# A change to a kernel

A Trainium2 kernel in Tile. Each change is traced through the code before it is run; then its result is given, and at the end why.

## The inputs

The reference program's inputs, by name, type and shape:

~~~text
L0_attn_hidden_states: float32 [1, 1024, 512]
L0_attn_wq: float32 [512, 6144]
L0_attn_wkv: float32 [512, 8256]
L0_attn_wo: float32 [4096, 512]
L0_ffn_W_gate: float32 [512, 8]
L0_ffn_b_gate: float32 [8]
L0_ffn_W_e: float32 [8, 512, 512]
L0_ffn_b_e: float32 [8, 512]
L1_attn_in_proj_w: float32 [10304, 512]
L1_attn_conv_weight: float32 [6144, 4]
L1_attn_conv_bias: float32 [6144]
L1_attn_dt_bias: float32 [64]
L1_attn_A_log: float32 [64]
L1_attn_D: float32 [64]
L1_attn_norm_weight: float32 [4096]
L1_attn_out_proj_w: float32 [512, 4096]
L1_ffn_W_up: float32 [512, 512]
L1_ffn_gate_w: float32 [4, 512]
L1_ffn_expert_bias: float32 [4]
L1_ffn_lora_A: float32 [4, 8, 512]
L1_ffn_lora_B: float32 [4, 512, 8]
~~~

## The kernel

This version passes the check below.

~~~python
from contextlib import ExitStack
import concourse.bass as bass
import concourse.tile as tile
from concourse import mybir
from concourse.masks import (
    make_causal_mask,
    make_identity,
    make_lower_triangular,
    make_upper_triangular,
)
from concourse._compat import with_exitstack
F32 = mybir.dt.float32
AF = mybir.ActivationFunctionType
ALU = mybir.AluOpType
AX = mybir.AxisListType
PSUM = bass.MemoryType.PSUM
P = 128
S = 1024
D = 512
NT = S // P
KT = D // P
EPS = 1e-5
AH = 32
ADN = 128
ADQ = 192
HG = 4
NE = 8
NE1 = 4
RANK = 8
MH = 64
MP = 64
MN = 128
MG = 8
MI = MH * MP
HPG = MH // MG
NCH = S // P
@with_exitstack
def macaron_kernel(
    ctx: ExitStack,
    tc: tile.TileContext,
    x_in: bass.AP,
    wq: bass.AP,
    wkv: bass.AP,
    wo: bass.AP,
    w_gate: bass.AP,
    b_gate: bass.AP,
    w_e: bass.AP,
    b_e: bass.AP,
    in_wt: bass.AP,
    conv_p: bass.AP,
    dt_bias: bass.AP,
    a_log: bass.AP,
    d_skip: bass.AP,
    norm_w: bass.AP,
    out_wt: bass.AP,
    up_wt: bass.AP,
    lora_gate_t: bass.AP,
    exp_bias: bass.AP,
    lora_b: bass.AP,
    out: bass.AP,
):
    nc = tc.nc
    const = ctx.enter_context(tc.tile_pool(name="const", bufs=1))
    wpool = ctx.enter_context(tc.tile_pool(name="wpool", bufs=4))
    lnp = ctx.enter_context(tc.tile_pool(name="lnp", bufs=2))
    pbig = ctx.enter_context(tc.tile_pool(name="pbig", bufs=2, space=PSUM))
    psml = ctx.enter_context(tc.tile_pool(name="psml", bufs=4, space=PSUM))
    x = const.tile([P, NT, D], F32, tag="x", name="x")
    hT = const.tile([P, KT, S], F32, tag="hT", name="hT")
    x_src = x_in.rearrange("(t p) d -> p t d", p=P)
    for t in range(NT):
        nc.sync.dma_start(x[:, t, :], x_src[:, t, :])
    ident = const.tile([P, P], F32, tag="ident", name="ident")
    make_identity(nc, ident)
    neg_half = const.tile([P, 1], F32, tag="neg_half", name="neg_half")
    nc.gpsimd.memset(neg_half, -0.5)
    upper = const.tile([P, P], F32, tag="upper", name="upper")
    make_upper_triangular(nc, upper, val=1.0, diag=True)
    after = const.tile([P, P], F32, tag="after", name="after")
    make_lower_triangular(nc, after, val=1.0, diag=False)
    ones = const.tile([P, P], F32, tag="ones", name="ones")
    nc.gpsimd.memset(ones, 1.0)
    causal = const.tile([P, P], F32, tag="causal", name="causal")
    make_causal_mask(nc, causal, mask_val=-1e30)
    rank8 = const.tile([P, NE], F32, tag="rank8", name="rank8")
    for e in range(NE):
        nc.gpsimd.memset(rank8[:, e : e + 1], float(NE - e))
    gate_w = const.tile([P, KT, NE], F32, tag="gate_w", name="gate_w")
    nc.scalar.dma_start(gate_w, w_gate.rearrange("(k p) e -> p k e", p=P))
    gate_b = const.tile([P, NE], F32, tag="gate_b", name="gate_b")
    nc.scalar.dma_start(gate_b, b_gate.partition_broadcast(P))
    lg_w = const.tile([P, KT, NE1 * RANK + NE1], F32, tag="lg_w", name="lg_w")
    nc.scalar.dma_start(lg_w, lora_gate_t.rearrange("(k p) c -> p k c", p=P))
    lb_w = const.tile([NE1 * RANK, D], F32, tag="lb_w", name="lb_w")
    nc.scalar.dma_start(lb_w, lora_b)
    ebias = const.tile([P, NE1], F32, tag="ebias", name="ebias")
    nc.scalar.dma_start(ebias, exp_bias.partition_broadcast(P))
    def weights(src, name):
        w = wpool.tile([P, KT, D], F32, tag="w", name=name)
        nc.sync.dma_start(w, src.rearrange("(k p) c -> p k c", p=P))
        return w
    def rsqrt(dst, src, scale, eps, n):
        nc.vector.tensor_scalar(dst, src, scale, eps, ALU.mult, ALU.add)
        nc.gpsimd.tensor_tensor(dst, dst, neg_half.to_broadcast([P, n]), ALU.pow)
    def transposes(src, n):
        ps = psml.tile([P, 512], F32, tag="ps", name="ps_tr")
        for i in range(n):
            nc.tensor.transpose(ps[:, i * P : (i + 1) * P], src(i), ident)
        return ps
    def layernorm():
        for t in range(NT):
            st = lnp.tile([P, 6], F32, tag="st", name="ln_st")
            nc.vector.bn_stats(st, x[:, t, :])
            mv = lnp.tile([P, 2], F32, tag="mv", name="ln_mv")
            nc.vector.bn_aggr(mv, st)
            rs = lnp.tile([P, 1], F32, tag="rs", name="ln_rs")
            rsqrt(rs, mv[:, 1:2], 1.0, EPS, 1)
            xn = lnp.tile([P, D], F32, tag="xn", name="ln_xn")
            nc.vector.tensor_scalar(xn, x[:, t, :], mv[:, 0:1], rs, ALU.subtract, ALU.mult)
            ps = transposes(lambda i: xn[:, i * P : (i + 1) * P], KT)
            nc.scalar.copy(
                hT[:, :, t * P : (t + 1) * P], ps.rearrange("p (k c) -> p k c", k=KT)
            )
    def first_of_max(pool, lg, n, tag):
        rk = rank8[:, NE - n : NE].unsqueeze(1).to_broadcast([P, NT, n])
        m = pool.tile([P, NT], F32, tag=f"{tag}m", name=f"{tag}_m")
        nc.vector.tensor_reduce(m, lg, AX.X, ALU.max)
        eq = pool.tile([P, NT, n], F32, tag=f"{tag}eq", name=f"{tag}_eq")
        nc.vector.tensor_tensor(
            eq, lg, m.unsqueeze(2).to_broadcast([P, NT, n]), ALU.is_equal
        )
        nc.vector.tensor_tensor(eq, eq, rk, ALU.mult)
        first = pool.tile([P, NT], F32, tag=f"{tag}f", name=f"{tag}_f")
        nc.vector.tensor_reduce(first, eq, AX.X, ALU.max)
        sel = pool.tile([P, NT, n], F32, tag=f"{tag}sel", name=f"{tag}_sel")
        nc.vector.tensor_tensor(
            sel, rk, first.unsqueeze(2).to_broadcast([P, NT, n]), ALU.is_equal
        )
        return sel
    def project(ps, cols, w, c0, n, t0):
        for k in range(KT):
            nc.tensor.matmul(
                ps[:, cols : cols + n],
                lhsT=w[:, k, c0 : c0 + P],
                rhs=hT[:, k, t0 : t0 + n],
                start=(k == 0),
                stop=(k == KT - 1),
            )
    def tokens_times(ps, t, w, n, last=True):
        for k in range(KT):
            nc.tensor.matmul(
                ps[:, :n],
                lhsT=hT[:, k, t * P : (t + 1) * P],
                rhs=w[:, k, :n],
                start=(k == 0),
                stop=(last and k == KT - 1),
            )
    def expert_ffn(tag):
        layernorm()
        with tc.tile_pool(name=f"{tag}r", bufs=1) as rp, tc.tile_pool(
            name=f"{tag}w", bufs=3
        ) as wk:
            lg = rp.tile([P, NT, NE], F32, tag="lg", name="lg")
            for t in range(NT):
                ps = psml.tile([P, 512], F32, tag="ps", name="ps_gate")
                tokens_times(ps, t, gate_w, NE)
                nc.vector.tensor_tensor(lg[:, t, :], ps[:, :NE], gate_b, ALU.add)
            sel1 = first_of_max(rp, lg, NE, "a")
            rest = rp.tile([P, NT, NE], F32, tag="rest", name="rest")
            nc.vector.scalar_tensor_tensor(rest, sel1, -3e38, lg, ALU.mult, ALU.add)
            sel2 = first_of_max(rp, rest, NE, "b")
            coef = rp.tile([P, NT, NE], F32, tag="coef", name="coef")
            nc.vector.tensor_tensor(coef, sel1, sel2, ALU.add)
            nc.vector.tensor_scalar(coef, coef, 0.25, None, ALU.mult)
            for e in range(NE):
                w = weights(w_e[e], "w_e")
                be = wk.tile([P, D], F32, tag="be", name="be")
                nc.sync.dma_start(be, b_e[e].partition_broadcast(P))
                for t in range(NT):
                    ps = psml.tile([P, 512], F32, tag="ps", name="ps_e")
                    tokens_times(ps, t, w, D)
                    y = wk.tile([P, D], F32, tag="y", name="y_e")
                    nc.vector.tensor_tensor(y, ps, be, ALU.add)
                    nc.scalar.activation(y, y, AF.Relu, scale=coef[:, t, e : e + 1])
                    nc.gpsimd.tensor_tensor(x[:, t, :], x[:, t, :], y, ALU.add)
    def lora_ffn(tag, store):
        layernorm()
        nz = NE1 * RANK
        with tc.tile_pool(name=f"{tag}r", bufs=1) as rp, tc.tile_pool(
            name=f"{tag}w", bufs=3
        ) as wk:
            w = weights(up_wt, "w_up")
            zl = rp.tile([P, NT, nz + NE1], F32, tag="zl", name="zl")
            for t in range(NT):
                ps = psml.tile([P, 512], F32, tag="ps", name="ps_z")
                tokens_times(ps, t, lg_w, nz + NE1)
                nc.scalar.copy(zl[:, t, :], ps[:, : nz + NE1])
            lg = rp.tile([P, NT, NE1], F32, tag="lg", name="lg1")
            nc.vector.tensor_tensor(
                lg, zl[:, :, nz:], ebias.unsqueeze(1).to_broadcast([P, NT, NE1]), ALU.add
            )
            sel = first_of_max(rp, lg, NE1, "a")
            zm = rp.tile([P, NT, NE1, RANK], F32, tag="zm", name="zm")
            nc.vector.tensor_tensor(
                zm,
                zl[:, :, :nz].rearrange("p t (e r) -> p t e r", r=RANK),
                sel.unsqueeze(3).to_broadcast([P, NT, NE1, RANK]),
                ALU.mult,
            )
            def finish(t, ps):
                pz = psml.tile([P, 512], F32, tag="ps", name="ps_zt")
                nc.tensor.transpose(
                    pz[:nz, :P], zm[:, t, :, :].rearrange("p e r -> p (e r)"), ident
                )
                zt = wk.tile([nz, P], F32, tag="zt", name="zt")
                nc.vector.tensor_copy(zt, pz[:nz, :P])
                nc.tensor.matmul(ps, lhsT=zt, rhs=lb_w, start=False, stop=True)
                nc.vector.scalar_tensor_tensor(
                    x[:, t, :], ps, 0.5, x[:, t, :], ALU.mult, ALU.add
                )
                if store:
                    nc.sync.dma_start(out[t * P : (t + 1) * P, :], x[:, t, :])
            pending = []
            for t in range(NT):
                ps = psml.tile([P, 512], F32, tag="ps", name="ps_up")
                tokens_times(ps, t, w, D, last=False)
                pending.append((t, ps))
                if len(pending) > 2:
                    finish(*pending.pop(0))
            for item in pending:
                finish(*item)
    def attention():
        layernorm()
        scale = float(ADQ) ** -0.5
        wq_h = wq.rearrange("(k p) (h c) -> p k h c", p=P, c=ADQ)
        with tc.tile_pool(name="a_v", bufs=2) as vp, tc.tile_pool(
            name="a_qk", bufs=2
        ) as qkp, tc.tile_pool(name="a_p", bufs=3) as pp, tc.tile_pool(
            name="a_pt", bufs=2
        ) as ptp, tc.tile_pool(name="a_o", bufs=5) as op, tc.tile_pool(
            name="a_s", bufs=6
        ) as sp:
            state = {"pending": []}
            def scores(qT, kT, qt):
                n = (qt + 1) * P
                ps = pbig.tile([P, S], F32, tag="pb", name="ps_s")
                for j in range(0, n, 512):
                    m = min(512, n - j)
                    nc.tensor.matmul(
                        ps[:, j : j + m],
                        lhsT=qT[:, qt * P : (qt + 1) * P],
                        rhs=kT[:, j : j + m],
                        start=True,
                        stop=True,
                    )
                nc.vector.tensor_tensor(
                    ps[:, n - P : n], ps[:, n - P : n], causal, ALU.add
                )
                nm = sp.tile([P, 1], F32, tag="nm", name="nm")
                nc.vector.tensor_reduce(nm, ps[:, :n], AX.X, ALU.max, negate=True)
                pr = pp.tile([P, S], F32, tag="pr", name="pr")
                sm = sp.tile([P, 1], F32, tag="sm", name="sm")
                nc.scalar.activation(pr[:, :n], ps[:, :n], AF.Exp, bias=nm, accum_out=sm)
                nc.vector.reciprocal(sm, sm)
                nc.vector.tensor_scalar(pr[:, :n], pr[:, :n], sm, None, ALU.mult)
                return pr
            def values(v, hh, pT, oT, qg):
                ps = psml.tile([P, 512], F32, tag="ps", name="ps_o")
                last = 4 * qg + 3
                for kb in range(last + 1):
                    lo = max(0, kb * P - qg * 512)
                    nc.tensor.matmul(
                        ps[:, lo:512],
                        lhsT=v[:, kb, hh * P : (hh + 1) * P],
                        rhs=pT[:, kb, lo:512],
                        start=(kb == 0),
                        stop=(kb == last),
                    )
                nc.vector.tensor_copy(oT[:, qg * 512 : (qg + 1) * 512], ps)
            def attend(pr, qt, v, hh, pT, oT, after_head):
                c = (qt % 4) * P
                for j in range(0, qt + 1, 4):
                    nb = min(4, qt + 1 - j)
                    ps = transposes(
                        lambda i: pr[:, (j + i) * P : (j + i + 1) * P], nb
                    )
                    dst = pT[:, j : j + nb, c : c + P]
                    src = ps[:, : nb * P].rearrange("p (b c) -> p b c", c=P)
                    if (qt + j // 4) % 2 == 0:
                        nc.vector.tensor_copy(dst, src)
                    else:
                        nc.scalar.copy(dst, src)
                if qt % 4 == 3:
                    values(v, hh, pT, oT, qt // 4)
                if after_head is not None:
                    after_head()
            def flush(depth):
                while len(state["pending"]) > depth:
                    attend(*state["pending"].pop(0))
            def project_out(w, heads):
                for t in range(NT):
                    ps = psml.tile([P, 512], F32, tag="ps", name="ps_wo")
                    for hh in range(HG):
                        nc.tensor.matmul(
                            ps,
                            lhsT=heads[hh][:, t * P : (t + 1) * P],
                            rhs=w[:, hh, :],
                            start=(hh == 0),
                            stop=(hh == HG - 1),
                        )
                    nc.vector.tensor_tensor(x[:, t, :], x[:, t, :], ps, ALU.add)
            for g in range(AH // HG):
                c0 = g * HG * ADN
                wv = weights(wkv[:, AH * ADN + c0 : AH * ADN + c0 + 512], "w_v")
                wqg = wpool.tile([P, KT, D], F32, tag="w", name="w_q")
                for k in range(KT):
                    nc.sync.dma_start(
                        wqg[:, k, :].rearrange("p (h c) -> p h c", c=ADN),
                        wq_h[:, k, g * HG : (g + 1) * HG, :ADN],
                    )
                wkg = weights(wkv[:, c0 : c0 + 512], "w_k")
                wog = weights(wo[c0 : c0 + 512, :], "w_o")
                v = vp.tile([P, NT, 512], F32, tag="v", name="v")
                for t in range(NT):
                    ps = psml.tile([P, 512], F32, tag="ps", name="ps_v")
                    tokens_times(ps, t, wv, 512)
                    nc.scalar.copy(v[:, t, :], ps)
                heads = []
                for hh in range(HG):
                    qT = qkp.tile([P, S], F32, tag="qT", name="qT")
                    kT = qkp.tile([P, S], F32, tag="kT", name="kT")
                    for w, dst, mul in ((wqg, qT, scale), (wkg, kT, None)):
                        ps = pbig.tile([P, S], F32, tag="pb", name="ps_qk")
                        for half in range(2):
                            project(ps, half * 512, w, hh * P, 512, half * 512)
                        if mul is None:
                            nc.vector.tensor_copy(dst, ps)
                        else:
                            nc.scalar.activation(dst, ps, AF.Copy, scale=mul)
                    oT = op.tile([P, S], F32, tag="oT", name="oT")
                    heads.append(oT)
                    pT = None
                    for qt in range(NT):
                        if qt % 4 == 0:
                            pT = ptp.tile([P, NT, 512], F32, tag="pT", name="pT")
                        pr = scores(qT, kT, qt)
                        done = None
                        if hh == HG - 1 and qt == NT - 1:
                            done = lambda w=wog, hs=heads: project_out(w, hs)
                        state["pending"].append((pr, qt, v, hh, pT, oT, done))
                        flush(1)
            flush(0)
    def mamba():
        layernorm()
        with ExitStack() as ms:
            mc = ms.enter_context(tc.tile_pool(name="m_c", bufs=1))
            conv = mc.tile([P, (MI + 2 * MG * MN) // P, 5], F32, tag="conv", name="conv")
            nc.scalar.dma_start(conv, conv_p)
            dsk = mc.tile([P, MH], F32, tag="dsk", name="dsk")
            nc.scalar.dma_start(dsk, d_skip.partition_broadcast(P))
            dtp = mc.tile([P, NCH, MH], F32, tag="dtp", name="dtp")
            ecum = mc.tile([P, NCH, MH], F32, tag="ecum", name="ecum")
            erev = mc.tile([P, NCH, MH], F32, tag="erev", name="erev")
            etot = mc.tile([P, NCH, MH], F32, tag="etot", name="etot")
            dta = mc.tile([P, NCH, MH], F32, tag="dta", name="dta")
            with tc.tile_pool(name="m_dt", bufs=1) as dp:
                w_dt = dp.tile([P, KT, MH], F32, tag="w_dt", name="w_dt")
                nc.scalar.dma_start(
                    w_dt,
                    in_wt[:, 2 * MI + 2 * MG * MN :].rearrange("(k p) h -> p k h", p=P),
                )
                dtb = dp.tile([P, MH], F32, tag="dtb", name="dtb")
                nc.scalar.dma_start(dtb, dt_bias.partition_broadcast(P))
                av = dp.tile([P, MH], F32, tag="av", name="av")
                nc.scalar.dma_start(av, a_log.partition_broadcast(P))
                nc.scalar.activation(av, av, AF.Exp)
                nc.vector.tensor_scalar(av, av, -1.0, None, ALU.mult)
                full = [P, NCH, MH]
                z = dp.tile(full, F32, tag="z", name="dt_z")
                for c in range(NCH):
                    ps = psml.tile([P, 512], F32, tag="ps", name="ps_dt")
                    tokens_times(ps, c, w_dt, MH)
                    nc.vector.tensor_tensor(z[:, c, :], ps[:, :MH], dtb, ALU.add)
                ez = dp.tile(full, F32, tag="ez", name="dt_e")
                nc.vector.scalar_tensor_tensor(ez, z, -1.0, z, ALU.mult, ALU.min)
                nc.scalar.activation(ez, ez, AF.Exp)
                u = dp.tile(full, F32, tag="u", name="dt_u")
                nc.vector.tensor_scalar(u, ez, 1.0, None, ALU.add)
                lnu = dp.tile(full, F32, tag="lnu", name="dt_ln")
                nc.scalar.activation(lnu, u, AF.Ln)
                nc.vector.tensor_scalar(u, u, -1.0, None, ALU.add)
                flat = dp.tile(full, F32, tag="flat", name="dt_flat")
                nc.vector.tensor_scalar(flat, u, 0.0, None, ALU.is_equal)
                nc.vector.tensor_tensor(lnu, lnu, flat, ALU.add)
                nc.vector.tensor_tensor(u, u, flat, ALU.add)
                nc.vector.reciprocal(u, u)
                nc.vector.tensor_tensor(lnu, lnu, u, ALU.mult)
                nc.vector.tensor_tensor(lnu, lnu, ez, ALU.mult)
                nc.vector.scalar_tensor_tensor(dtp, z, 0.0, lnu, ALU.max, ALU.add)
                nc.vector.tensor_tensor(
                    dta, dtp, av.unsqueeze(1).to_broadcast(full), ALU.mult
                )
                nc.vector.tensor_scalar(dta, dta, -1e30, None, ALU.max)
                for lhs, dst in ((upper, ecum), (after, erev), (ones, etot)):
                    ps = psml.tile([P, 512], F32, tag="ps", name="ps_cum")
                    nc.tensor.matmul(
                        ps,
                        lhsT=lhs,
                        rhs=dta.rearrange("p c h -> p (c h)"),
                        start=True,
                        stop=True,
                    )
                    nc.scalar.activation(
                        dst.rearrange("p c h -> p (c h)"), ps, AF.Exp
                    )
            bcp = ms.enter_context(tc.tile_pool(name="m_bc", bufs=2))
            bp = ms.enter_context(tc.tile_pool(name="m_b", bufs=1))
            xtp = ms.enter_context(tc.tile_pool(name="m_xt", bufs=10))
            sgp = ms.enter_context(tc.tile_pool(name="m_sg", bufs=9))
            w2 = ms.enter_context(tc.tile_pool(name="m_w2", bufs=2))
            ep = ms.enter_context(tc.tile_pool(name="m_e", bufs=4))
            heads = [P, HPG, MP]
            def conv_silu(ps, ct, dst):
                nc.scalar.activation(
                    dst, ps, AF.Identity, bias=conv[:, ct, 4:5], scale=conv[:, ct, 3:4]
                )
                for s in (1, 2, 3):
                    nc.vector.scalar_tensor_tensor(
                        dst[:, s:],
                        ps[:, : S - s],
                        conv[:, ct, 3 - s : 4 - s],
                        dst[:, s:],
                        ALU.mult,
                        ALU.add,
                    )
                nc.scalar.activation(dst, dst, AF.Silu)
            def to_tokens(src, put):
                for c0 in (0, 4):
                    ps = transposes(
                        lambda i: src[:, (c0 + i) * P : (c0 + i + 1) * P], 4
                    )
                    put(c0, ps)
            for g in range(MG):
                w_x = weights(in_wt[:, MI + g * 512 : MI + (g + 1) * 512], "w_x")
                w_bc = wpool.tile([P, KT, D], F32, tag="w", name="w_bc")
                for i in range(2):
                    b0 = 2 * MI + i * MG * MN + g * MN
                    nc.sync.dma_start(
                        w_bc[:, :, i * P : (i + 1) * P],
                        in_wt[:, b0 : b0 + P].rearrange("(k p) c -> p k c", p=P),
                    )
                w_g = weights(in_wt[:, g * 512 : (g + 1) * 512], "w_g")
                w_o = weights(out_wt[g * 512 : (g + 1) * 512, :], "w_out")
                nw = w2.tile([P, D], F32, tag="nw", name="nw")
                nc.sync.dma_start(nw, norm_w[g * 512 : (g + 1) * 512].partition_broadcast(P))
                bT = bp.tile([P, S], F32, tag="bT", name="bT")
                cT = bcp.tile([P, S], F32, tag="cT", name="cT")
                btok = bcp.tile([P, NCH, P], F32, tag="btok", name="btok")
                xtok = [xtp.tile([P, D], F32, tag="xtok", name="xtok") for _ in range(NCH)]
                def put_b(c0, ps):
                    nc.vector.tensor_copy(
                        btok[:, c0 : c0 + 4, :].rearrange("p c n -> p (c n)"), ps
                    )
                def put_x(i):
                    def put(c0, ps):
                        for j in range(4):
                            dst = xtok[c0 + j][:, i * P : (i + 1) * P]
                            if j % 2:
                                nc.vector.tensor_copy(dst, ps[:, j * P : (j + 1) * P])
                            else:
                                nc.scalar.copy(dst, ps[:, j * P : (j + 1) * P])
                    return put
                later = None
                for i in range(6):
                    ps = pbig.tile([P, S], F32, tag="pb", name="ps_conv")
                    w, col = (w_bc, i * P) if i < 2 else (w_x, (i - 2) * P)
                    for half in range(2):
                        project(ps, half * 512, w, col, 512, half * 512)
                    if i == 0:
                        dst, ct, put = bT, MI // P + g, put_b
                    elif i == 1:
                        dst, ct, put = cT, MI // P + MG + g, None
                    else:
                        dst = w2.tile([P, S], F32, tag="xc", name="xc")
                        ct, put = 4 * g + i - 2, put_x(i - 2)
                    conv_silu(ps, ct, dst)
                    if later is not None:
                        to_tokens(*later)
                    later = (dst, put) if put is not None else None
                sg = []
                for c in range(NCH):
                    ps = psml.tile([P, 512], F32, tag="ps", name="ps_g")
                    tokens_times(ps, c, w_g, 512)
                    sgc = sgp.tile([P, D], F32, tag="sg", name="sg")
                    nc.scalar.activation(sgc, ps, AF.Silu)
                    nc.gpsimd.tensor_tensor(sgc, sgc, nw, ALU.mult)
                    sg.append(sgc)
                    if c == 0 and later is not None:
                        to_tokens(*later)
                gt = bcp.tile([P, NCH, P], F32, tag="gt", name="gt")
                for c0 in (0, 4):
                    ps = psml.tile([P, 512], F32, tag="ps", name="ps_bc")
                    for i in range(4):
                        tok = slice((c0 + i) * P, (c0 + i + 1) * P)
                        nc.tensor.matmul(
                            ps[:, i * P : (i + 1) * P],
                            lhsT=bT[:, tok],
                            rhs=cT[:, tok],
                            start=True,
                            stop=True,
                        )
                    nc.vector.tensor_tensor(
                        gt[:, c0 : c0 + 4, :],
                        ps.rearrange("p (c l) -> p c l", l=P),
                        upper.unsqueeze(1).to_broadcast([P, 4, P]),
                        ALU.mult,
                    )
                h0 = g * HPG
                prev = {"state": None}
                def per_head(a, c, h0=h0):
                    return a[:, c, h0 : h0 + HPG].unsqueeze(2).to_broadcast(heads)
                def as_heads(a):
                    return a.rearrange("p (h d) -> p h d", d=MP)
                def decays(c, gt=gt, xtok=xtok, h0=h0, per_head=per_head):
                    es = []
                    for q in range(2):
                        m = w2.tile([P, 4, P], F32, tag="m", name="m_seg")
                        ha = h0 + 4 * q
                        nc.gpsimd.tensor_tensor(
                            m,
                            upper.unsqueeze(1).to_broadcast([P, 4, P]),
                            dta[:, c, ha : ha + 4].unsqueeze(2).to_broadcast([P, 4, P]),
                            ALU.mult,
                        )
                        ps = psml.tile([P, 512], F32, tag="ps", name="ps_seg")
                        nc.tensor.matmul(
                            ps,
                            lhsT=after,
                            rhs=m.rearrange("p h l -> p (h l)"),
                            start=True,
                            stop=True,
                        )
                        e = ep.tile([P, 4, P], F32, tag="e", name="e_seg")
                        nc.scalar.activation(e.rearrange("p h l -> p (h l)"), ps, AF.Exp)
                        nc.vector.tensor_tensor(
                            e, e, gt[:, c, :].unsqueeze(1).to_broadcast([P, 4, P]), ALU.mult
                        )
                        es.append(e)
                    xdt = w2.tile([P, D], F32, tag="xdt", name="xdt")
                    nc.gpsimd.tensor_tensor(
                        as_heads(xdt), as_heads(xtok[c]), per_head(dtp, c), ALU.mult
                    )
                    xw = None
                    if c < NCH - 1:
                        xw = w2.tile([P, D], F32, tag="xw", name="xw")
                        nc.gpsimd.tensor_tensor(
                            as_heads(xw), as_heads(xdt), per_head(erev, c), ALU.mult
                        )
                    xd = w2.tile([P, D], F32, tag="xd", name="xd")
                    nc.gpsimd.tensor_tensor(
                        as_heads(xd),
                        as_heads(xtok[c]),
                        dsk[:, h0 : h0 + HPG].unsqueeze(2).to_broadcast(heads),
                        ALU.mult,
                    )
                    return es, xdt, xw, xd
                def scan(c, es, xdt, xw, xd, cT=cT, btok=btok, sg=sg, prev=prev, per_head=per_head):
                    before = prev["state"]
                    pd = psml.tile([P, 512], F32, tag="ps", name="ps_diag")
                    for h in range(HPG):
                        nc.tensor.matmul(
                            pd[:, h * MP : (h + 1) * MP],
                            lhsT=es[h // 4][:, h % 4, :],
                            rhs=xdt[:, h * MP : (h + 1) * MP],
                            start=True,
                            stop=True,
                        )
                    y = w2.tile([P, D], F32, tag="y", name="y_m")
                    nc.vector.tensor_tensor(y, pd, xd, ALU.add)
                    if before is not None:
                        po = psml.tile([P, 512], F32, tag="ps", name="ps_off")
                        nc.tensor.matmul(
                            po,
                            lhsT=cT[:, c * P : (c + 1) * P],
                            rhs=before,
                            start=True,
                            stop=True,
                        )
                        yo = w2.tile([P, D], F32, tag="yo", name="yo")
                        nc.vector.tensor_tensor(
                            as_heads(yo), as_heads(po), per_head(ecum, c), ALU.mult
                        )
                        nc.vector.tensor_tensor(y, y, yo, ALU.add)
                    if c < NCH - 1:
                        pst = psml.tile([P, 512], F32, tag="ps", name="ps_st")
                        nc.tensor.matmul(pst, lhsT=btok[:, c, :], rhs=xw, start=True, stop=True)
                        st = w2.tile([P, D], F32, tag="state", name="state")
                        if before is None:
                            nc.vector.tensor_copy(st, pst)
                        else:
                            nc.gpsimd.tensor_tensor(
                                as_heads(st), as_heads(before), per_head(etot, c), ALU.mult
                            )
                            nc.vector.tensor_tensor(st, st, pst, ALU.add)
                        prev["state"] = st
                    yn = w2.tile([P, D], F32, tag="yn", name="yn")
                    ss = w2.tile([P, 1], F32, tag="ss", name="ss")
                    nc.scalar.activation(yn, y, AF.Square, accum_out=ss)
                    rsqrt(ss, ss, 1.0 / D, EPS, 1)
                    nc.vector.scalar_tensor_tensor(yn, y, ss, sg[c], ALU.mult, ALU.mult)
                    return c, yn
                def project_out(c, yn, w_o=w_o):
                    ps = transposes(lambda i: yn[:, i * P : (i + 1) * P], 4)
                    yt = w2.tile([P, 4, P], F32, tag="yt", name="yt")
                    nc.scalar.copy(yt.rearrange("p k c -> p (k c)"), ps)
                    po = psml.tile([P, 512], F32, tag="ps", name="ps_out")
                    for k in range(4):
                        nc.tensor.matmul(
                            po, lhsT=yt[:, k, :], rhs=w_o[:, k, :], start=(k == 0), stop=(k == 3)
                        )
                    nc.vector.tensor_tensor(x[:, c, :], x[:, c, :], po, ALU.add)
                ready = decays(0)
                done = None
                for c in range(NCH):
                    nxt = decays(c + 1) if c + 1 < NCH else None
                    now = scan(c, *ready)
                    if done is not None:
                        project_out(*done)
                    ready, done = nxt, now
                project_out(*done)
    expert_ffn("f0")
    attention()
    expert_ffn("f1")
    lora_ffn("f2", False)
    mamba()
    lora_ffn("f3", True)
def kernel(**inputs):
    import numpy as np
    import concourse.bacc as bacc
    from concourse.bass_utils import run_bass_kernel_spmd
    a = {k: np.asarray(v) for k, v in inputs.items()}
    n_conv = (MI + 2 * MG * MN) // P
    conv_p = np.concatenate(
        [a["L1_attn_conv_weight"], a["L1_attn_conv_bias"][:, None]], axis=1
    )
    laid = {
        "x": a["L0_attn_hidden_states"].reshape(S, D),
        "wq": a["L0_attn_wq"],
        "wkv": a["L0_attn_wkv"],
        "wo": a["L0_attn_wo"],
        "w_gate": a["L0_ffn_W_gate"],
        "b_gate": a["L0_ffn_b_gate"],
        "w_e": a["L0_ffn_W_e"],
        "b_e": a["L0_ffn_b_e"],
        "in_wt": a["L1_attn_in_proj_w"].T,
        "conv_p": conv_p.reshape(n_conv, P, 5).transpose(1, 0, 2),
        "dt_bias": a["L1_attn_dt_bias"],
        "a_log": a["L1_attn_A_log"],
        "d_skip": a["L1_attn_D"],
        "norm_w": a["L1_attn_norm_weight"],
        "out_wt": a["L1_attn_out_proj_w"].T,
        "up_wt": a["L1_ffn_W_up"].T,
        "lora_gate_t": np.concatenate(
            [a["L1_ffn_lora_A"].reshape(NE1 * RANK, D), a["L1_ffn_gate_w"]], axis=0
        ).T,
        "exp_bias": a["L1_ffn_expert_bias"],
        "lora_b": a["L1_ffn_lora_B"].transpose(0, 2, 1).reshape(NE1 * RANK, D),
    }
    nc = bacc.Bacc("TRN2", target_bir_lowering=False, num_devices=1)
    arrays, args = {}, []
    for name, value in laid.items():
        value = np.ascontiguousarray(value)
        arrays[f"in_{name}_dram"] = value
        args.append(
            nc.dram_tensor(
                f"in_{name}_dram", value.shape, mybir.dt.from_np(value.dtype), kind="ExternalInput"
            ).ap()
        )
    args.append(nc.dram_tensor("out_0_dram", (S, D), F32, kind="ExternalOutput").ap())
    with tile.TileContext(nc) as tc:
        macaron_kernel(tc, *args)
    r = run_bass_kernel_spmd(nc, [arrays], core_ids=[0])
    return r.results[0]["out_0_dram"].reshape(1, S, D)
~~~

## The check

Each version is built for the chip and then run in the instruction-level simulator with its race detector on. The run must end, and the outputs must be finite and agree with the reference within bounds. A version can fail by a data race, a semaphore race, a deadlock, NaN or inf, wrong values, a read of memory that it has not written, or a refusal by the build. The simulator fills memory that was never written with NaN and refuses most reads of bytes that still belong to an earlier tile. Tile gives a tile its slot at its first write; tiles of one tag take their slots in the order in which the code first writes them, while other ready work may be reordered; a deadlock over slots is found when the kernel is built. The race detector takes semaphore waits and drains, with what follows from them, as order. Queue order serves between TensorE's matmuls and transposes, except in the row-tile case below; on another engine it does not order a compute instruction's write after an earlier compute instruction's read, whatever the distance. It also counts as data races, when nothing orders them, two engines on one PSUM bank and 32-partition quadrant, reads included; two matmuls from different row tiles of one tiling mode into one bank and quadrant; and two Pool instructions in which different Q7 cores both read or both write the same 16 partitions, the cores being counted from each operand's start partition. A wait on an engine's compute instruction covers its earlier compute instructions. Most reads of SBUF or PSUM bytes last written under another tensor's name are refused, padding included.

## Change 1, to the kernel above

~~~diff
--- before.py
+++ after.py
@@ -10,6 +10,8 @@
 )
 from concourse._compat import with_exitstack
 F32 = mybir.dt.float32
+I32 = mybir.dt.int32
+U32 = mybir.dt.uint32
 AF = mybir.ActivationFunctionType
 ALU = mybir.AluOpType
 AX = mybir.AxisListType
@@ -25,6 +27,7 @@
 ADQ = 192
 HG = 4
 NE = 8
+NS = 2 * S // P + NE - 1
 NE1 = 4
 RANK = 8
 MH = 64
@@ -65,6 +68,9 @@
     lnp = ctx.enter_context(tc.tile_pool(name="lnp", bufs=2))
     pbig = ctx.enter_context(tc.tile_pool(name="pbig", bufs=2, space=PSUM))
     psml = ctx.enter_context(tc.tile_pool(name="psml", bufs=4, space=PSUM))
+    dram = ctx.enter_context(tc.tile_pool(name="dram", bufs=1, space=bass.MemoryType.DRAM))
+    rows = dram.tile([S, D], F32, tag="rows", name="rows")
+    outs = dram.tile([NS * P, D], F32, tag="outs", name="outs")
     x = const.tile([P, NT, D], F32, tag="x", name="x")
     hT = const.tile([P, KT, S], F32, tag="hT", name="hT")
     x_src = x_in.rearrange("(t p) d -> p t d", p=P)
@@ -78,6 +84,19 @@
     make_upper_triangular(nc, upper, val=1.0, diag=True)
     after = const.tile([P, P], F32, tag="after", name="after")
     make_lower_triangular(nc, after, val=1.0, diag=False)
+    lanes = const.tile([P, P], F32, tag="lanes", name="lanes")
+    steps = const.tile([P, NS + 1], F32, tag="steps", name="steps")
+    number = const.tile([P, 2 * NT], F32, tag="number", name="number")
+    with tc.tile_pool(name="counts", bufs=1) as cp:
+        counts = cp.tile([P, P], I32, tag="counts", name="counts")
+        nc.gpsimd.iota(counts, pattern=[[1, P]], base=0, channel_multiplier=0)
+        nc.vector.tensor_copy(lanes, counts)
+        nc.vector.tensor_scalar(steps, lanes[:, : NS + 1], float(P), None, ALU.mult)
+        numbers = cp.tile([P, 2, NT], I32, tag="numbers", name="numbers")
+        nc.gpsimd.iota(
+            numbers, pattern=[[0, 2], [P, NT]], base=0, channel_multiplier=1
+        )
+        nc.vector.tensor_copy(number, numbers.rearrange("p i t -> p (i t)"))
     ones = const.tile([P, P], F32, tag="ones", name="ones")
     nc.gpsimd.memset(ones, 1.0)
     causal = const.tile([P, P], F32, tag="causal", name="causal")
@@ -107,7 +126,7 @@
         for i in range(n):
             nc.tensor.transpose(ps[:, i * P : (i + 1) * P], src(i), ident)
         return ps
-    def layernorm():
+    def layernorm(keep=None):
         for t in range(NT):
             st = lnp.tile([P, 6], F32, tag="st", name="ln_st")
             nc.vector.bn_stats(st, x[:, t, :])
@@ -115,7 +134,10 @@
             nc.vector.bn_aggr(mv, st)
             rs = lnp.tile([P, 1], F32, tag="rs", name="ln_rs")
             rsqrt(rs, mv[:, 1:2], 1.0, EPS, 1)
-            xn = lnp.tile([P, D], F32, tag="xn", name="ln_xn")
+            if keep is None:
+                xn = lnp.tile([P, D], F32, tag="xn", name="ln_xn")
+            else:
+                xn = keep[:, t, :]
             nc.vector.tensor_scalar(xn, x[:, t, :], mv[:, 0:1], rs, ALU.subtract, ALU.mult)
             ps = transposes(lambda i: xn[:, i * P : (i + 1) * P], KT)
             nc.scalar.copy(
@@ -156,10 +178,22 @@
                 stop=(last and k == KT - 1),
             )
     def expert_ffn(tag):
-        layernorm()
-        with tc.tile_pool(name=f"{tag}r", bufs=1) as rp, tc.tile_pool(
-            name=f"{tag}w", bufs=3
-        ) as wk:
+        with tc.tile_pool(name=f"{tag}wa", bufs=1) as wap, tc.tile_pool(
+            name=f"{tag}r", bufs=1
+        ) as rp, tc.tile_pool(name=f"{tag}w", bufs=3) as wk:
+            w_all = wap.tile([P, NE, KT, D], F32, tag="w_all", name="w_all")
+            b_all = wap.tile([P, NE, D], F32, tag="b_all", name="b_all")
+            for e in range(NE):
+                nc.sync.dma_start(
+                    w_all[:, e, :, :], w_e[e].rearrange("(k p) c -> p k c", p=P)
+                )
+                nc.sync.dma_start(b_all[:, e, :], b_e[e].partition_broadcast(P))
+            before = rp.tile([P, P], F32, tag="before", name="before")
+            make_upper_triangular(nc, before, val=1.0, diag=False)
+            xn_all = rp.tile([P, NT, D], F32, tag="xn", name="xn_all")
+            layernorm(xn_all)
+            for t in range(NT):
+                nc.sync.dma_start(rows[t * P : (t + 1) * P, :], xn_all[:, t, :])
             lg = rp.tile([P, NT, NE], F32, tag="lg", name="lg")
             for t in range(NT):
                 ps = psml.tile([P, 512], F32, tag="ps", name="ps_gate")
@@ -169,20 +203,162 @@
             rest = rp.tile([P, NT, NE], F32, tag="rest", name="rest")
             nc.vector.scalar_tensor_tensor(rest, sel1, -3e38, lg, ALU.mult, ALU.add)
             sel2 = first_of_max(rp, rest, NE, "b")
-            coef = rp.tile([P, NT, NE], F32, tag="coef", name="coef")
-            nc.vector.tensor_tensor(coef, sel1, sel2, ALU.add)
-            nc.vector.tensor_scalar(coef, coef, 0.25, None, ALU.mult)
-            for e in range(NE):
-                w = weights(w_e[e], "w_e")
-                be = wk.tile([P, D], F32, tag="be", name="be")
-                nc.sync.dma_start(be, b_e[e].partition_broadcast(P))
-                for t in range(NT):
-                    ps = psml.tile([P, 512], F32, tag="ps", name="ps_e")
-                    tokens_times(ps, t, w, D)
-                    y = wk.tile([P, D], F32, tag="y", name="y_e")
-                    nc.vector.tensor_tensor(y, ps, be, ALU.add)
-                    nc.scalar.activation(y, y, AF.Relu, scale=coef[:, t, e : e + 1])
-                    nc.gpsimd.tensor_tensor(x[:, t, :], x[:, t, :], y, ALU.add)
+            sums = rp.tile([P, NT + 1, NE], F32, tag="sums", name="sums")
+            nc.gpsimd.memset(sums[:, 0, :], 0.0)
+            both = rp.tile([P, NT, NE], F32, tag="both", name="both")
+            nc.vector.tensor_tensor(both, sel1, sel2, ALU.add)
+            for t in range(NT):
+                nc.vector.tensor_tensor(
+                    sums[:, t + 1, :], sums[:, t, :], both[:, t, :], ALU.add
+                )
+            ps = psml.tile([P, 512], F32, tag="ps", name="ps_rank")
+            ne = NT * NE
+            nc.tensor.matmul(
+                ps[:, ne : ne + NE], lhsT=ones, rhs=sums[:, NT, :], start=True, stop=True
+            )
+            nc.tensor.matmul(
+                ps[:, :ne],
+                lhsT=ones,
+                rhs=sums[:, :NT, :].rearrange("p t e -> p (t e)"),
+                start=True,
+                stop=False,
+            )
+            nc.tensor.matmul(
+                ps[:, :ne],
+                lhsT=before,
+                rhs=both.rearrange("p t e -> p (t e)"),
+                start=False,
+                stop=True,
+            )
+            more = rp.tile([P, NE, NT], F32, tag="more", name="more")
+            nc.vector.tensor_tensor(
+                more,
+                ps[:, ne : ne + NE].unsqueeze(2).to_broadcast([P, NE, NT]),
+                steps[:, :NT].unsqueeze(1).to_broadcast([P, NE, NT]),
+                ALU.is_gt,
+            )
+            nt = rp.tile([P, NE], F32, tag="nt", name="n_tiles")
+            nc.vector.tensor_reduce(nt, more, AX.X, ALU.add)
+            nc.vector.tensor_scalar(nt, nt, 1.0, None, ALU.max)
+            ends = rp.tile([P, NE], F32, tag="ends", name="ends")
+            nc.vector.tensor_tensor_scan(
+                ends, ones[:, :NE], nt, 0.0, ALU.mult, ALU.add
+            )
+            base = rp.tile([P, NE], F32, tag="base", name="base")
+            nc.vector.tensor_tensor(base, ends, nt, ALU.subtract)
+            at = rp.tile([P, NT, NE], F32, tag="at", name="at")
+            nc.vector.scalar_tensor_tensor(
+                at,
+                base.unsqueeze(1).to_broadcast([P, NT, NE]),
+                float(P),
+                ps[:, :ne].rearrange("p (t e) -> p t e", e=NE),
+                ALU.mult,
+                ALU.add,
+            )
+            slot = []
+            pos = rp.tile([P, 2, NT], F32, tag="pos", name="pos")
+            for i, sel in enumerate((sel1, sel2)):
+                mine = rp.tile([P, NT, NE], F32, tag=f"mine{i}", name="mine")
+                nc.vector.tensor_tensor(mine, at, sel, ALU.mult)
+                nc.vector.tensor_reduce(pos[:, i, :], mine, AX.X, ALU.add)
+                mi = rp.tile([P, NT], U32, tag=f"mi{i}", name="slot_i")
+                nc.vector.tensor_copy(mi, pos[:, i, :])
+                slot.append(mi)
+            n2 = 2 * NT
+            flat = pos.rearrange("p i t -> p (i t)")
+            past = rp.tile([P, n2, NS + 1], F32, tag="past", name="past_s")
+            nc.vector.tensor_tensor(
+                past,
+                flat.unsqueeze(2).to_broadcast([P, n2, NS + 1]),
+                steps.unsqueeze(1).to_broadcast([P, n2, NS + 1]),
+                ALU.is_ge,
+            )
+            inn = rp.tile([P, n2, NS], F32, tag="inn", name="in_s")
+            nc.vector.tensor_tensor(
+                inn, past[:, :, :NS], past[:, :, 1:], ALU.subtract
+            )
+            nc.vector.tensor_tensor(
+                inn, inn, number.unsqueeze(2).to_broadcast([P, n2, NS]), ALU.mult
+            )
+            tile_of = rp.tile([P, n2], F32, tag="tile_of", name="tile_of")
+            nc.vector.tensor_reduce(tile_of, past[:, :, 1:], AX.X, ALU.add)
+            row_of = rp.tile([P, n2], F32, tag="row_of", name="row_of")
+            nc.vector.scalar_tensor_tensor(
+                row_of, tile_of, -float(P), flat, ALU.mult, ALU.add
+            )
+            ps = psml.tile([P, 512], F32, tag="ps", name="ps_slot")
+            for j in range(n2):
+                at_row = wk.tile([P, P], F32, tag="at_row", name="at_row")
+                nc.vector.tensor_scalar(
+                    at_row, lanes, row_of[:, j : j + 1], None, ALU.is_equal
+                )
+                nc.tensor.matmul(
+                    ps[:, :NS],
+                    lhsT=at_row,
+                    rhs=inn[:, j, :],
+                    start=(j == 0),
+                    stop=(j == n2 - 1),
+                )
+            token = rp.tile([P, NS], U32, tag="token", name="token")
+            nc.vector.tensor_copy(token, ps[:, :NS])
+            past = rp.tile([P, NS, NE], F32, tag="past", name="past")
+            nc.vector.tensor_tensor(
+                past,
+                ends.unsqueeze(1).to_broadcast([P, NS, NE]),
+                lanes[:, :NS].unsqueeze(2).to_broadcast([P, NS, NE]),
+                ALU.is_le,
+            )
+            of = rp.tile([P, NS], F32, tag="of", name="of_f")
+            nc.vector.tensor_reduce(of, past, AX.X, ALU.add)
+            nc.vector.tensor_scalar(of, of, float(NE - 1), None, ALU.min)
+            of_i = rp.tile([P, NS], I32, tag="of_i", name="of_i")
+            nc.vector.tensor_copy(of_i, of)
+            for s in range(NS):
+                xs = wk.tile([P, D], F32, tag="xs", name="xs")
+                nc.gpsimd.indirect_dma_start(
+                    out=xs,
+                    out_offset=None,
+                    in_=rows,
+                    in_offset=bass.IndirectOffsetOnAxis(ap=token[:, s : s + 1], axis=0),
+                    bounds_check=S - 1,
+                    oob_is_err=True,
+                )
+                ps = transposes(lambda i: xs[:, i * P : (i + 1) * P], KT)
+                xt = wk.tile([P, KT, P], F32, tag="xt", name="xt_s")
+                nc.scalar.copy(xt.rearrange("p k c -> p (k c)"), ps)
+                low, high = max(0, s - (NS - NE)), min(s, NE - 1)
+                ep = nc.tensor.value_load(of_i[0:1, s : s + 1], min_val=low, max_val=high)
+                ev = nc.vector.value_load(of_i[0:1, s : s + 1], min_val=low, max_val=high)
+                ps = psml.tile([P, 512], F32, tag="ps", name="ps_e")
+                for k in range(KT):
+                    nc.tensor.matmul(
+                        ps,
+                        lhsT=xt[:, k, :],
+                        rhs=w_all[:, bass.ds(ep, 1), k, :].rearrange("p e c -> p (e c)"),
+                        start=(k == 0),
+                        stop=(k == KT - 1),
+                    )
+                y = wk.tile([P, D], F32, tag="y", name="y_e")
+                nc.vector.tensor_tensor(
+                    y,
+                    ps,
+                    b_all[:, bass.ds(ev, 1), :].rearrange("p e c -> p (e c)"),
+                    ALU.add,
+                )
+                nc.scalar.activation(y, y, AF.Relu, scale=0.25)
+                nc.scalar.dma_start(outs[s * P : (s + 1) * P, :], y)
+            for t in range(NT):
+                for i in range(2):
+                    g = wk.tile([P, D], F32, tag=("xs", "y")[i], name="g_e")
+                    nc.gpsimd.indirect_dma_start(
+                        out=g,
+                        out_offset=None,
+                        in_=outs,
+                        in_offset=bass.IndirectOffsetOnAxis(ap=slot[i][:, t : t + 1], axis=0),
+                        bounds_check=NS * P - 1,
+                        oob_is_err=True,
+                    )
+                    nc.vector.tensor_tensor(x[:, t, :], x[:, t, :], g, ALU.add)
     def lora_ffn(tag, store):
         layernorm()
         nz = NE1 * RANK
~~~

### Trace

1. The hunks, in order.
- `I32`, `U32`; `NS` = 2·1024/128 + 8 − 1 = 23.
- DRAM pool: `rows` [1024, 512], `outs` [2944, 512].
- `const` gains `lanes`, `steps` [P, 24], `number` [P, 16], filled from two iotas in pool `counts`.
- `layernorm(keep)` writes `xn` into a slice of `keep`.
- `expert_ffn`: pools `wa`, `r`, `w`; `w_all`, `b_all`, `before`, `xn_all`, stores to `rows`.
- The dense loop becomes ranking (`ps_rank`), slot tables (`ps_slot`), 23 gathered slot tiles with register-selected experts, and a gather back into `x`.

2. SBUF in `expert_ffn`, bytes per partition, small tiles rounded to 32.
- `const`: x 16384, hT 16384, six [P, P] tiles 3072, neg_half 32, rank8 32, gate_w 128, gate_b 32, lg_w 576, lb_w 2048, ebias 32, steps 96, number 64: 38880.
- `wpool` 4 × 8192 = 32768. `lnp` 2 × (2048 + 96) = 4288.
- `wa`: 65536 + 16384 = 81920.
- `wk`: xs, xt, y at 2048, at_row at 512, three each: 19968.
- `rp`: xn 16384, before 512, past 1536, inn 1472, the rest about 4 KiB: about 24000.
The total is about 201800, or 197 KiB, against the 208 KiB or so that the Trainium skill (SBUF — State Buffer) gives as usable. It fits.

Attention and mamba gain only 672 bytes of `const`. Mamba: 38880 + 32768 + 4288, `m_c` about 11456, `m_bc` 24576, `m_b` 4096, `m_xt` 20480, `m_sg` 18432, `m_e` 8192, `m_w2` 2 × (4096 + 10 × 2048 + 32) = 49216. The sum is 212384. That is within 5 KiB of the usable amount, about 212,800, so `m_c` is recounted: conv 48 × 5 × 4 = 960, dsk 256, five × 2048 = 10240, total 11456. The `m_w2` tags of 2048 bytes are nw, m, xdt, xw, xd, y, yo, state, yn, yt: ten. 212384 leaves about 400 bytes. It fits narrowly, provided the released pools `counts` and `m_dt` give their bytes back.

3. `ps_rank` and the written-bits. The first matmul (`start=True`) writes columns 64..71. The second (`start=True, stop=False`) clears the bank's bits and writes 0..63. Does it destroy the totals? The Trainium skill (PSUM — Partial Sum Buffer) states that such a matmul clears bits and leaves data, and the group at 64..71 is already finished. The third (`start=False`) adds onto 0..63, whose bits the second set. The order as written is safe.

4. Rank values. `sums[:, 0]` is memset to 0, and `sums[:, t+1]` adds `both[:, t]`. `ones`ᵀ·`sums[:, t]` counts the tokens of earlier tiles per expert. `before[k, m]` = 1 for k < m, by the same convention as `upper` used as `lhsT` for `ecum`, so it adds the earlier tokens in the tile. The helper's lines are left out. Ranks per expert are distinct, 0..count−1. `sel1` and `sel2` pick different experts since `rest` pushes the first to −3e38, finite.

5. Tiles per expert. `more` compares count > 0, 128, …, 896; a count is at most 1024, so eight steps suffice. `nt` = max(1, ⌈count/128⌉). Can the sum pass 23? With m non-empty experts, Σ⌈c/128⌉ ≤ ⌊(2048 + 127m)/128⌋ = 15 + m, and the empty ones add 8 − m: 23. So `pos` < 2944, inside `bounds_check=NS * P - 1`.

6. Register bounds. `of[s]` counts `ends[e] <= s`, capped at 7. As `nt` ≥ 1, `ends[e]` ≥ e + 1, so `of[s]` ≤ s. As `ends[7]` ≤ 23, `ends[e]` ≤ 16 + e, so `of[s]` ≥ s − 15. s = 0: [0, 0]. s = 16: low 1, and `ends[0]` ≤ 16 gives at least 1. s = 22: [7, 7], and `ends[6]` ≤ 22. The promises hold, and `bass.ds(ep, 1)` stays inside `w_all`.

7. Inverse table. For pos = 300: `past` is 1 at steps 0, 128, 256; `inn` is 1 at s = 2; `tile_of` = 2; `row_of` = 44. `number[p, i, t]` = 128t + p. The 16 matmuls sum `at_row[p, r]`·`inn[p, j, s]` into `ps[r, s]`, one term per used slot, in one group starting at j = 0. Unused slots get 0 and gather row 0 of `rows`, which is written. All values lie in 0..1023.

8. Tag `past` twice in `rp` with `bufs=1`. The second tile needs the slot of `past_s`. The readers of `past_s` are the writes of `inn` and `tile_of`, both earlier on VectorE and independent of the second tile. No cycle forms. `mine0/1` and `mi0/1` have separate tags, so both `slot` tiles stay live.

9. Slots in the loops. `xs`, `xt`, `y`, `at_row` rotate through three slots, each consumed within its trip. `psml` holds two tiles per trip out of four. In the last loop `g` reuses tags `xs` and `y` after trip 22's transposes and store, neither of which depends on `g`. Nothing waits backwards.

10. First reads. `rows` is fully written by eight stores before the first gather; `outs` by 23 stores, all rows, before the last loop. Both are pool tiles, so the gathers are ordered after the stores through the tile's access history, and f1's stores after f0's gathers. `lanes`, `steps`, `number` are written before use. `w_all` and `b_all` are written for all eight experts.

11. Operand legality. GpSimd touches no PSUM. `more`, `at` and the bias add each take one PSUM input. All tensors start at partition 0. The register offset sits on the matmul's moving operand and on a VectorE SBUF read, and PSUM writes stay fp32 and static. The gather is fp32 to fp32, with repeats only on the source side; the Trainium skill (DMA: Bandwidth & Descriptors) forbids repeats on the destination. The `scalar_tensor_tensor` for `at` has 3-D operands of equal shape [128, 8, 8].

12. PSUM readers per bank. `ps_rank`, `ps_slot` and `ps_e` are read by VectorE alone, the transpose tile by ScalarE alone, each after its TensorE writes. No two engines meet on a bank unordered.

13. Values. The old code added relu(0.25·(xn·W_e + b_e)) for the two chosen experts and relu(0) for the rest. The new code computes the same for slot `pos`, whose expert is `of[tile]` because `base[e]` ≤ tile < `ends[e]`. The removed GpSimd add on `x` is replaced by a VectorE add on the same tile, which carries its own dependencies.

14. Weighing. No certain fault was found. The tightest point is mamba's SBUF total, about 400 bytes under the limit by step 2; the builder's handling of `value_load` is not printed. The riskiest new access is `w_all[:, bass.ds(ep, 1), k, :]`, closed by `nt = max(nt, 1.0)` with `NS` = 23 and the `min` to 7. The version is expected to pass, with a build refusal the likeliest alternative.

Verdict before the run: it passes the check (chance of passing: 66 in 100).

### Result

The version passed the check. It also gave the right result on a Trainium2 chip.

## Why change 1 passed

A near version produced NaN or inf:

~~~text
NonfiniteError: rows_72 has 4096 nan elements, 6.25%
~~~

From that version to this one (the hunks that bear on the fault; 2 others are left out):

~~~diff
--- before.py
+++ after.py
@@ -70,5 +70,5 @@
     psml = ctx.enter_context(tc.tile_pool(name="psml", bufs=4, space=PSUM))
     dram = ctx.enter_context(tc.tile_pool(name="dram", bufs=1, space=bass.MemoryType.DRAM))
-    rows = dram.tile([NS * P, D], F32, tag="rows", name="rows")
+    rows = dram.tile([S, D], F32, tag="rows", name="rows")
     outs = dram.tile([NS * P, D], F32, tag="outs", name="outs")
     x = const.tile([P, NT, D], F32, tag="x", name="x")
@@ -184,6 +189,10 @@
                 )
                 nc.sync.dma_start(b_all[:, e, :], b_e[e].partition_broadcast(P))
+            before = rp.tile([P, P], F32, tag="before", name="before")
+            make_upper_triangular(nc, before, val=1.0, diag=False)
             xn_all = rp.tile([P, NT, D], F32, tag="xn", name="xn_all")
             layernorm(xn_all)
+            for t in range(NT):
+                nc.sync.dma_start(rows[t * P : (t + 1) * P, :], xn_all[:, t, :])
             lg = rp.tile([P, NT, NE], F32, tag="lg", name="lg")
             for t in range(NT):
@@ -248,27 +257,54 @@
             )
             slot = []
+            pos = rp.tile([P, 2, NT], F32, tag="pos", name="pos")
             for i, sel in enumerate((sel1, sel2)):
                 mine = rp.tile([P, NT, NE], F32, tag=f"mine{i}", name="mine")
                 nc.vector.tensor_tensor(mine, at, sel, ALU.mult)
-                mf = rp.tile([P, NT], F32, tag=f"mf{i}", name="slot_f")
-                nc.vector.tensor_reduce(mf, mine, AX.X, ALU.add)
+                nc.vector.tensor_reduce(pos[:, i, :], mine, AX.X, ALU.add)
                 mi = rp.tile([P, NT], U32, tag=f"mi{i}", name="slot_i")
-                nc.vector.tensor_copy(mi, mf)
+                nc.vector.tensor_copy(mi, pos[:, i, :])
                 slot.append(mi)
-            for t in range(NT):
-                for i in range(2):
-                    nc.gpsimd.indirect_dma_start(
-                        out=rows,
-                        out_offset=bass.IndirectOffsetOnAxis(ap=slot[i][:, t : t + 1], axis=0),
-                        in_=xn_all[:, t, :],
-                        in_offset=None,
-                        bounds_check=NS * P - 1,
-                        oob_is_err=True,
-                    )
+            n2 = 2 * NT
+            flat = pos.rearrange("p i t -> p (i t)")
+            past = rp.tile([P, n2, NS + 1], F32, tag="past", name="past_s")
+            nc.vector.tensor_tensor(
+                past,
+                flat.unsqueeze(2).to_broadcast([P, n2, NS + 1]),
+                steps.unsqueeze(1).to_broadcast([P, n2, NS + 1]),
+                ALU.is_ge,
+            )
+            inn = rp.tile([P, n2, NS], F32, tag="inn", name="in_s")
+            nc.vector.tensor_tensor(
+                inn, past[:, :, :NS], past[:, :, 1:], ALU.subtract
+            )
+            nc.vector.tensor_tensor(
+                inn, inn, number.unsqueeze(2).to_broadcast([P, n2, NS]), ALU.mult
+            )
+            tile_of = rp.tile([P, n2], F32, tag="tile_of", name="tile_of")
+            nc.vector.tensor_reduce(tile_of, past[:, :, 1:], AX.X, ALU.add)
+            row_of = rp.tile([P, n2], F32, tag="row_of", name="row_of")
+            nc.vector.scalar_tensor_tensor(
+                row_of, tile_of, -float(P), flat, ALU.mult, ALU.add
+            )
+            ps = psml.tile([P, 512], F32, tag="ps", name="ps_slot")
+            for j in range(n2):
+                at_row = wk.tile([P, P], F32, tag="at_row", name="at_row")
+                nc.vector.tensor_scalar(
+                    at_row, lanes, row_of[:, j : j + 1], None, ALU.is_equal
+                )
+                nc.tensor.matmul(
+                    ps[:, :NS],
+                    lhsT=at_row,
+                    rhs=inn[:, j, :],
+                    start=(j == 0),
+                    stop=(j == n2 - 1),
+                )
+            token = rp.tile([P, NS], U32, tag="token", name="token")
+            nc.vector.tensor_copy(token, ps[:, :NS])
             past = rp.tile([P, NS, NE], F32, tag="past", name="past")
             nc.vector.tensor_tensor(
                 past,
                 ends.unsqueeze(1).to_broadcast([P, NS, NE]),
-                order.unsqueeze(2).to_broadcast([P, NS, NE]),
+                lanes[:, :NS].unsqueeze(2).to_broadcast([P, NS, NE]),
                 ALU.is_le,
             )
@@ -280,5 +316,12 @@
             for s in range(NS):
                 xs = wk.tile([P, D], F32, tag="xs", name="xs")
-                nc.sync.dma_start(xs, rows[s * P : (s + 1) * P, :])
+                nc.gpsimd.indirect_dma_start(
+                    out=xs,
+                    out_offset=None,
+                    in_=rows,
+                    in_offset=bass.IndirectOffsetOnAxis(ap=token[:, s : s + 1], axis=0),
+                    bounds_check=S - 1,
+                    oob_is_err=True,
+                )
                 ps = transposes(lambda i: xs[:, i * P : (i + 1) * P], KT)
                 xt = wk.tile([P, KT, P], F32, tag="xt", name="xt_s")
~~~

The weak place is the padding of the slot tiles. There are `NS * P` = 2944 slots and only 2 × 1024 = 2048 assignments, so 896 slots have no token.

The near version sized `rows` as `[NS * P, D]`, scattered tokens into it by `slot[i]`, and then loaded whole tiles with `nc.sync.dma_start(xs, rows[s * P : (s + 1) * P, :])`. The padding rows were never written, and the simulator fills such memory with NaN. The message counts 4096 NaN at 6.25%, so 65536 elements: one [128, 512] tile with 8 unwritten rows. It is likely the first slot tile that is not full.

This version removes the unwritten rows. `rows` is `[S, D]` and is fully written by the eight stores of `xn_all[:, t, :]`. Each slot gathers by `token[:, s : s + 1]`. The `ps_slot` group starts at `j == 0` and adds zero where no `at_row` and `inn` pair matches, so an empty slot gets token 0, a written row. Its output in `outs` is finite, and no `slot[i]` index names it.

The deciding rule comes from the check and the message: memory that was never written holds NaN, so every DRAM row that a load reads must have been written.

The trace in hindsight. Steps 7 and 10 decided it: empty slots get token 0, and `rows` is fully written before the first gather. The trace did not count the 896 padding slots that make this necessary. The totals recount: `const` 38880, mamba 212384, about 400 bytes under the usable amount of about 212,800. Step 2's `rp` figure was an estimate. Step 4 rested on the left-out mask helper, step 10 on Tile ordering DRAM pool tiles, and steps 6 and 14 on the unprinted `value_load`. The result settles these: the build found space, accepted the register-selected operands, and the values agreed.

To carry over. When a change routes tokens into padded slot tiles through DRAM, count slots against assignments and find what each empty slot reads. A gather whose default index names a written row is safe; a whole-tile load after a scatter that leaves slots of the tile empty reads rows that nothing wrote, unless they were filled before.
